# A change to a kernel

A Trainium2 kernel in raw Bass. Each change is traced through the code before it is run; then its result is given, and at the end why.

## The inputs

From the reference program:

~~~python
kernel_name = 'mk_xattn_ffn_d2_seqx_r8_12bbb5'
~~~

The reference program's inputs, by name, type and shape:

~~~text
x: float32 [4, 512, 128]
ctx_1024: float32 [4, 32, 128]
L0_xattn_ln_m_g: float32 [128]
L0_xattn_ln_m_b: float32 [128]
L0_xattn_ln_l_g: float32 [128]
L0_xattn_ln_l_b: float32 [128]
L0_xattn_Wq: float32 [128, 1024]
L0_xattn_Wkv: float32 [128, 2048]
L0_xattn_Wout: float32 [1024, 128]
L0_ffn_router_w: float32 [128, 8]
L0_ffn_router_b: float32 [8]
L0_ffn_w1: float32 [8, 128, 1024]
L0_ffn_w2: float32 [8, 512, 128]
L1_xattn_w_q: float32 [128, 128]
L1_xattn_w_kv: float32 [128, 16]
L1_xattn_w_concat: float32 [128, 128]
L1_ffn_Wr: float32 [128, 8]
L1_ffn_Wg: float32 [8, 128, 256]
L1_ffn_Wu: float32 [8, 128, 256]
L1_ffn_Wd: float32 [8, 256, 128]
~~~

## The kernel

This version passes the check below. Parts that the changes do not touch are left out, as marked.

~~~python
from contextlib import ExitStack
import concourse.bass as bass
from concourse import mybir
F32 = mybir.dt.float32
F32R = mybir.dt.float32r
I32 = mybir.dt.int32
U32 = mybir.dt.uint32
ALU = mybir.AluOpType
ACT = mybir.ActivationFunctionType
AX = mybir.AxisListType
P = 128
BANK = 512
EPS = 1e-5
class Steps:
    def __init__(self, sem, names):
        self.sem, self.names = sem, names
    def at(self, run, name):
        return self.sem, run * len(self.names) + self.names.index(name) + 1
def rounds(background, order, steps, lanes):
    for _ in range(steps):
        for job in background[:lanes]:
            try:
                name = next(job)
            except StopIteration:
                background.remove(job)
                continue
            if name is not None:
                order.append(name)
def build(nc, x, ctx, lnm_g, lnm_b, lnl_g, lnl_b, Wq, Wkv, Wout, rw, rb, w1, w2, cq, ckv, cc, Wr, Wg, Wu, Wd, out):
    B, S, D = x.shape
    M = ctx.shape[1]
    INNER = Wq.shape[1]
    DH = 64
    H = INNER // DH
    E = rw.shape[1]
    F_B = w2.shape[1]
    F_D = Wd.shape[1]
    HC = 16
    DC = D // HC
    TPB = S // P
    NT = B * TPB
    KT = S // P
    TOPS_OF = TPB + 1
    PAIRS = H // 2
    N = B * S
    ROW = D + 2
    TILES_B = (N - E) // P + E
    TILES_D = (2 * N - E) // P + E
    KNOWN = [(B - 1, B), (2, 3, B)]
    FIRST = [(0, *(-(-((w + 1) * k * S - E * (P - 1)) // P) - w for k in KNOWN[w][:-1])) for w in range(2)]
    EARLY = [FIRST[0][1], FIRST[1][1]]
    BEGUN = 2
    LAG = (1, 2)
    GROUP = 4
    RING = 12
    OTS = GROUP + 2
    ALL = B * PAIRS
    assert D == P and B * M == P and S == BANK and HC * M == BANK
    with ExitStack() as stack:
        def sb(name, *shape, dt=F32):
            return stack.enter_context(nc.sbuf_tensor(name, [P, *shape], dt))
        def sem(name):
            return stack.enter_context(nc.semaphore(name))
        X = sb("X", NT, D)
        NRM = sb("NRM", TPB, ROW)
        WC = sb("WC", 4, D)
        WKREP = WC[:, 3, :]
        CTX, CTXN, CT = (WC[:, i, :] for i in range(3))
        STATS = sb("STATS", B, TPB, 6)
        MV = sb("MV", B, TPB, 2)
        RSTD = sb("RSTD", B, TPB)
        NMR = sb("NMR", B, TPB)
        MINUS_HALF = sb("MINUS_HALF", TPB)
        IDENT = sb("IDENT", P)
        ONES = sb("ONES", P)
        GAINS = sb("GAINS", 4)
        GROWS = WC[0:4, 3, :]
        XT = sb("XT", S)
        CTH = sb("CTH", P, dt=F32R)
        CTL = sb("CTL", P, dt=F32R)
        CTRAW = sb("CTRAW", P)
        WOUT = sb("WOUT", PAIRS, D)
        KCH = sb("KCH", PAIRS, P, dt=F32R)
        KCF = sb("KCF", PAIRS, P)
        TOPS = sb("TOPS", TPB, 2, 2)
        TOPT = sb("TOPT", P + 16 * TPB)
        MINUS = sb("MINUS", P, dt=F32R)
        with ExitStack() as queries:
            QF = queries.enter_context(nc.sbuf_tensor("QF", [P, GROUP, S], F32))
            TOPROW = queries.enter_context(nc.sbuf_tensor("TOPROW", [P, GROUP, S], F32R))
        BIG = sb("BIG", 3, KT * INNER)
        V = BIG[:, 1:3, :].rearrange("p k (t n) -> p k t n", t=KT)
        VC = sb("VC", B, PAIRS // GROUP, P)
        PT = sb("PT", 4, KT, S)
        PTT = PT[:, :, :, :].rearrange("p a k n -> p (a k n)").rearrange("p (r t h n) -> p r t h n", r=2, t=KT, h=2)
        PTC = sb("PTC", 2, 2, S)
        WA = PT[:, 0:2, :, :].rearrange("p a k n -> p (a k n)")[:, 0:3 * INNER]
        PSUMS = sb("PSUMS", 2, 2, S)
        ROWS_F = sb("ROWS_F", GROUP + 1, 32)
        REC = sb("REC", S)
        RECS = sb("RECS", S, dt=F32R)
        SPREAD_F = PT[:, 2, 0, :].rearrange("p (a n) -> p a n", a=GROUP)
        MINUS_F = PT[:, 2, 1, 0:P]
        SPREAD = sb("SPREAD", GROUP, P, dt=F32R)
        OT = sb("OT", OTS, S)
        RW = sb("RW", 2, E)
        RB = sb("RB", E)
        RBT = RB[:, :].unsqueeze(1).broadcast_to([P, TPB, E])
        TIE = sb("TIE", TPB, E)
        ROUT = sb("ROUT", 2, 6, TPB, E)
        RSM = sb("RSM", 2, 8, TPB)
        PLACE = sb("PLACE", 2, 3, TPB, E)
        SLOT = sb("SLOT", 2, 2, TPB, dt=I32)
        RUN = sb("RUN", 2, NT + 1, E)
        LOWER = sb("LOWER", P)
        TOKEN = sb("TOKEN", 2 * NT)
        EMPTY = sb("EMPTY", ROW)
        LIST_ROWS = [E * N + TILES_B * P, E * N + TILES_D * P]
        NUMBERS = [sb(f"NUMBERS_{w}", LIST_ROWS[i] // P, dt=I32)[:, :] for i, w in enumerate("bd")]
        LIN = sb("LIN", E * NT)
        INCL = sb("INCL", E, E)
        TAB = sb("TAB", 4, E)
        ROW_OF = sb("ROW_OF", TILES_D, dt=I32)
        DONE = sb("DONE", E)
        NEXT = sb("NEXT", E)
        LINB = sb("LINB", TILES_D)
        W_OF = sb("W_OF", TILES_D, dt=I32)
        KREP = PT[:, 1, 0, 0:P]
        VREP = sb("VREP", B, DC)
        with ExitStack() as first:
            def sb1(name, *shape):
                return first.enter_context(nc.sbuf_tensor(name, [P, *shape], F32R))
            WH = sb1("WH", 3, INNER)
            WL = sb1("WL", 3, INNER)
            XTH = sb1("XTH", 2, S)
            XTL = sb1("XTL", 2, S)
            QH = sb1("QH", 2, S)
            QL = sb1("QL", 2, S)
            KH = sb1("KH", 2, S)
            KL = sb1("KL", 2, S)
        W2ALL = sb("W2ALL", E * F_B)
        SIL = sb("SIL", 3, BANK)
        XGT = sb("XGT", 3, P)
        XG = sb("XG", RING, ROW)
        PASSED = sb("PASSED", TILES_D, E)
        SHIFT = sb("SHIFT", TILES_D, E)
        HAS = sb("HAS", E, NT)
        TAB8 = sb("TAB8", E, E)
        LINROW = sb("LINROW", 2, TILES_D)
        WS = sb("WS", 4, BANK)
        YS = sb("YS", 8, P)
        CMASK = sb("CMASK", HC)
        CMASK4 = sb("CMASK4", 4)
        CTREP = PT[:, 0, 2, :].rearrange("p (b c k) -> p b c k", b=B, c=4)
        C_BUFS = PTC[:, :, :, :].rearrange("p a b n -> p (a b n)")
        KBD = C_BUFS[:, 0:B * P].rearrange("p (b h k) -> p b h k", b=B, h=4)
        TOPC = C_BUFS[:, BANK:2 * BANK].rearrange("p (t c n) -> p t c n", t=TPB, c=4)
        TOPROWC = C_BUFS[:, 2 * BANK:3 * BANK]
        MINUSC = C_BUFS[:, 3 * BANK:3 * BANK + P]
        VBD = C_BUFS[:, 3 * BANK + P:3 * BANK + P + B * 32].rearrange("p (b n) -> p b n", b=B)
        SUMBD = C_BUFS[:, 3 * BANK + P + B * 32:3 * BANK + P + (B + 1) * 32]
        PSUM = stack.enter_context(nc.psum_tensor("PSUM", [P, 8, BANK], F32))
        W1G, W1U = BIG[:, 0, :], BIG[:, 1, :]
        WGUALL = BIG[:, 0, :]
        WDALL = BIG[:, 1, 0:E * 2 * F_D]
        INTS = [PSUMS[:, 0, i, 0:E * NT].bitcast(I32) for i in range(2)]
        TOKEN_INTS = PSUMS[:, 0, 0, E * NT:E * NT + NT].bitcast(I32)
        NORMS = [BIG[:, 2, i * TPB * ROW:(i + 1) * TPB * ROW] for i in range(2 * B - 1)]
        NORM = [NORMS[b].rearrange("p (t n) -> p t n", t=TPB) for b in range(B)]
        NORM2 = [NORMS[B + b].rearrange("p (t n) -> p t n", t=TPB) for b in range(B - 1)] + [NRM[:, :, :]]
        FEAT = [OT[:, b, :] for b in range(B)]
        QT = [NORMS[b][:, 0:S] for b in range(B)]
        OC = PSUMS[:, :, 0, :]
        def dram(name, rows, width):
            return nc.dram_tensor(name, [rows, width], F32, kind="Internal").ap()
        LIST = [dram("lists_b", E * N + TILES_B * P, ROW), dram("lists_d", E * N + TILES_D * P, ROW)]
        RES = [dram("results_b", N + LIST_ROWS[0], D), dram("results_d", 2 * N + LIST_ROWS[1], D)]
# ... lines 178 to 190 left out
        CONST = Steps(sem("consts"), ["ident0", "ident", "half", "ones", "empty", "numbers", "topt", "minus0", "rows0", "spread0",
# ... lines 192 to 199 left out
        RUN_OF = {name: i for i, name in enumerate(runs)}
        LN = Steps(sem("ln"), ["stats", "aggr"])
        LNP = Steps(sem("ln_pool"), ["eps", "less", "rstd", "bias"])
        s_nrm = sem("normed")
        LNB = [Steps(sem(f"ln_{b}"), ["stats", "aggr"]) for b in range(B)]
        LNBP = [Steps(sem(f"ln_pool_{b}"), ["eps", "less", "rstd", "bias"]) for b in range(B)]
# ... lines 206 to 210 left out
        TURN_OF = {name: i + 1 for i, name in enumerate(turns)}
        s_tr = sem("lane_turned")
        CTD = Steps(sem("ctx_dve"), ["ct", "low", "raw"])
        s_cth = sem("ctx_high")
        XTD = Steps(sem("features_dve"), ["feat", "low"])
# ... lines 216 to 242 left out
        TABLES = Steps(sem("tables"), ["has", "used", "mul", "shift", "incl", "incl2", "passed", "moved", "row", "row_of",
                                       "exp", "w_of"])
        EARLY_TABLES = Steps(sem("early_tables"), ["has", "used", "mul", "shift", "incl", "incl2", "passed", "moved", "row",
                                                   "row_of", "exp", "w_of", "done", "next", "base"])
        MID_TABLES = Steps(sem("mid_tables"), EARLY_TABLES.names)
        s_tx, s_xt = sem("list_turned"), sem("list_kept")
        s_ws = sem("expert_weights_kept")
        s_gu, s_sil, s_hid = sem("gate_up"), sem("silu"), sem("hidden")
        s_dn, s_ysc = sem("down"), sem("scaled")
        CMASKS = Steps(sem("masks"), ["one", "from", "head", "topc", "minus0", "minus1", "minus2", "minus3", "minus4"])
        CD = Steps(sem("kv_dve"), ["wk", "ctrep", "krep", "vrep", "mask4"])
        CP = Steps(sem("kv_pe"), ["k", "v"])
        s_kb, s_vb = sem("kb"), sem("vb")
        s_taken = [sem("taken_b"), sem("taken_d")]
        CPP = [Steps(sem(f"c_pe{b}"), ["turn", "q", "top", "topturn", "scores", "sums", "pv", "made"]) for b in range(B)]
        CPA = [Steps(sem(f"c_act{b}"), ["feat", "q", "toprow", "exp0", "exp1"]) for b in range(B)]
        CPD = [Steps(sem(f"c_dve{b}"), ["top0", "top1", "rec", "normed"]) for b in range(B)]
        s_cadd = sem("c_added")
        TAKES_BANKS = {"values", "context_values", "qk", "top", "max_turn", "scores", "context_scores", "context_sums", "spread", "out", "a_turn", "r0_turn", "r0_logits", "r0_run"}
        ITERATION = (
# ... lines 263 to 265 left out
        def put(i, at, name, a):
            beside[i].setdefault(at, []).append((name, a))
# ... lines 268 to 309 left out
        for i in range(ALL):
            for at in ITERATION:
                if at[0] == "s":
                    order.append(("scores", (i, int(at[1]))))
                elif at in ("qk", "mt") and i + 1 < ALL:
                    order.append(("qk" if at == "qk" else "max_turn", i + 1))
                elif at[0] == "t" and i + 1 < ALL:
                    order.append(("top", (i + 1, int(at[1]))))
                elif at[0] == "p":
                    order += [("pv", (i - 1, int(at[1])))] if i else instead[int(at[1])]
                elif at == "rows" and i and i % 2 == 0:
                    order.append(("rows", i - 1))
                else:
# ... lines 323 to 329 left out
        rest += [("one_over", (last, c)) for c in range(1, 4)] + [("context_sums", (last, 1), 4, 2), ("context_add", (last, 1)),
                 ("e_tables", 2), ("masks", 0)]
        rest += [("kv", 0), ("kv_kept", 0), ("spread", GROUP * last, 0, 2), ("spread", GROUP * last + 2, 4, 2), ("ex", 0), ("ex", 1),
                 ("ek", 0), ("ek", 1), ("e_tables", 3), ("out", last, 0, 1), ("add", last), ("ew", 0), ("ew", 1), ("eg", 0), ("r0_stats", b),
                 ("r0_rstd", b), ("kv_spread", 0), ("es", 0), ("ew", 2), ("ex", 2), ("ek", 2), ("eg", 1), ("ed", 0), ("eg", 2), ("r0_out", b),
                 ("r0_turn", b, 4, 1), ("es", 1), ("r0_logits", b, 5, 1), ("r0_top", b), ("ew", 3), ("ed", 1), ("ex", 3), ("r0_hot", b),
                 ("ek", 3), ("r0_run", b, 4, 1), ("r0_slot", b), ("r0_send", b), ("table", 0), ("eg", 3), ("es", 2), ("ew", 4),
                 ("table", 1), ("ev", 0), ("ed", 2), ("table", 2), ("es", 3), ("ex", 4), ("ek", 4), ("table", 3),
                 ("ev", 1), ("eg", 4), ("table", 4), ("ev", 2), ("table", 5), ("es", 4), ("ed", 3),
                 ("ev", 3), ("ed", 4), ("ev", 4)]
        order_a, place, out_at, sums_at = [], 0, {}, {}
# ... lines 341 to 347 left out
        for name, a, *banks in rest:
            order_a.append((name, a, *(banks or (0, 0))))
            if name == "out":
                out_at[a] = order_a[-1][2]
            if name == "context_sums":
                sums_at[a] = order_a[-1][2]
        scored = [(name, a) for name, a, place, banks in order_a if name in ("scores", "context_scores")]
        SCORED = {step: i + 1 for i, step in enumerate(scored)}
        def scores_of(i):
            return SCORED["scores", (i, KT - 1)]
        def context_of(g):
            return SCORED["context_scores", g]
        order_c = [(step.rstrip("01234"), int(step[-1])) for step in (
            "c_stats0 c_scale0 c_norm0 c_stats1 c_scale1 c_feat0 c_stats2 c_scale2 c_norm1 c_q0 c_feat1 c_stats3 "
            "c_norm2 c_top0 c_q1 c_topturn0 c_scores0 c_feat2 c_top1 c_scale3 c_norm3 c_pv0 c_topturn1 c_scores1 "
            "c_feat3 c_proj0 r_stats0 r_scale0 c_pv1 c_q2 r_norm0 c_q3 c_top2 r_turn0 r_logits0 c_topturn2 r_hot0 "
            "r_rest0 c_proj1 r_stats1 c_scores2 r_scale1 r_norm1 r_run0 r_slot0 r_front0 c_top3 r_back0 c_pv2 r_turn1 "
            "c_topturn3 r_logits1 c_scores3 r_hot1 r_rest1 c_proj2 r_stats2 r_run1 r_slot1 r_scale2 c_pv3 r_norm2 "
            "r_turn2 r_front1 r_logits2 r_hot2 r_back1 r_rest2 c_proj3 r_stats3 r_run2 r_scale3 r_norm3 r_slot2 e_tables0 "
            "r_turn3 ew0 ew1 ew2 e_tables1 r_logits3 ex0 ex1 ek0 ek1 r_hot3 r_front2 eg0 ex2 eg1 r_rest3 r_back2 r_run3 es0 ew3 es1 "
            "ew4 ex3 r_slot3 r_front3 r_back3 eh0 ek2 eh1 ek3").split()]
        def rows_done(which, b):
            return s_sent[which][b % 2], 16 * TPB * (which + 1) * (b // 2 + 1)
        def over_e(v):
            return v.unsqueeze(2).broadcast_to([P, TPB, E])
        def stage(which):
            FF, tiles = (F_B, TILES_B) if which == 0 else (F_D, TILES_D)
            return FF, tiles, 0 if which == 0 else TILES_B
        def kept_weights(which, j, n):
            g = stage(which)[2] + j
            return WS[:, 2 * (g % 2) + n, :] if which == 0 else WS[:, g % 4, :]
        def tables_of(which, j):
            level = FIRST[which].index(j)
            steps = (EARLY_TABLES, MID_TABLES)[level] if level < len(FIRST[which]) - 1 else TABLES
            return steps, which if steps is not MID_TABLES else 0
        def table_made(which, j, name):
            steps, run = tables_of(which, j)
            return steps.at(run, name)
        def tile_banks(which, j):
            if which == 0:
                return (3 if j == 1 else 7, (2, 0)[j % 2], (6, 5)[j % 2]) if j < EARLY[0] else (6 + j % 2, (2, 0)[j % 2], 4 + j % 2)
            return (6, 5)[j % 2] if j < 4 else (7, 5)[j % 2], j % 3, (6, 4)[j % 2]
        def fetched(g):
            return s_x[g % 8], 16 * (g // 8 + 1)
        def scattered(g):
            return s_y[g % 8], 16 * (g // 8 + 1)
        def sync_program(sp):
            sp.dma_start(CTX, ctx.rearrange("b m d -> (b m) d")).then_inc(ld_ctx, 16)
            sp.dma_start(X[:, 0:TPB, :], x_v[:, 0]).then_inc(ld_x[0], 16)
            sp.dma_start(WA[:, INNER:2 * INNER], Wkv[:, 0:INNER]).then_inc(ld_wk, 16)
            for i, v in enumerate((lnl_g, lnl_b, lnm_g, lnm_b)):
# ... lines 399 to 429 left out
            for c in range(F_B // P):
                sp.dma_start(W2ALL[:, :].rearrange("p (e c n) -> p c e n", e=E, c=F_B // P)[:, c],
                             w2.rearrange("e (c p) n -> c p e n", p=P)[c]).then_inc(ld_w2, 16)
            def gates_of(first, end):
                sp.dma_start(W1G.rearrange("p (e n) -> p e n", e=E)[:, first:end, :],
                             w1[first:end, :, 0:F_B].rearrange("e p n -> p e n")).then_inc(ld_w1, 16)
            sp.wait_ge(s_sc, context_of(2 * B - 1))
            gates_of(0, E - 1)
            sp.wait_ge(s_sc, len(scored))
            gates_of(E - 1, E)
            for which in range(2):
# ... lines 441 to 476 left out
        def pool_program(pool):
# ... lines 478 to 488 left out
            def constants():
# ... lines 490 to 505 left out
                pool.affine_select(out=ROWS_F[:, GROUP, 0:GROUP], in_=ROWS_F[:, GROUP, 0:GROUP], compare_op=ALU.is_ge, fill=0.0,
                                   base=0, pattern=[[-M, GROUP]], channel_multiplier=1).then_inc(CONST.sem, 1)
                pool.wait_ge(*CONST.at(0, "rows_c1"))
                pool.affine_select(out=ROWS_F[:, GROUP, 0:GROUP], in_=ROWS_F[:, GROUP, 0:GROUP], compare_op=ALU.is_ge, fill=0.0,
                                   base=M - 1, pattern=[[M, GROUP]], channel_multiplier=-1).then_inc(CONST.sem, 1)
                pool.iota(TOKEN_INTS, [[S, B], [1, TPB]], base=0, channel_multiplier=TPB).then_inc(CONST.sem, 1)
                pool.iota(INTS[1][:, :], [[P, E * NT]], base=0, channel_multiplier=0).then_inc(CONST.sem, 1)
                for k in range(2):
                    pool.wait_ge(*CONST.at(0, f"spread{k}"))
# ... lines 515 to 548 left out
            def send(which, b, rows, parts):
                for k, t in parts:
                    pool.indirect_dma_start(
                        LIST[which], bass.IndirectOffsetOnAxis(ap=SLOT[:, b % 2, k, t:t + 1].bitcast(U32), axis=0),
                        rows[k][:, t, :], None).then_inc(s_sent[which][b % 2], 16)
            def scatter(which, j):
                g = stage(which)[2] + j
                pool.wait_ge(s_ysc, g + 1)
                pool.indirect_dma_start(
                    RES[which], bass.IndirectOffsetOnAxis(ap=XG[:, g % RING, D:D + 1].bitcast(U32), axis=0),
                    YS[:, g % 8, :], None).then_inc(s_y[g % 8], 16)
# ... lines 560 to 562 left out
            for name, a, place, banks in order_a:
# ... lines 564 to 582 left out
                elif name == "masks":
                    pool.wait_ge(s_sc, len(scored))
                    pool.memset(CMASK[:, :], 1.0).then_inc(CMASKS.sem, 1)
                    pool.wait_ge(*CMASKS.at(0, "one"))
# ... lines 587 to 628 left out
        def scalar_program(act):
            def normalise(run, j, src, dst, n, made=LNP, normed=s_nrm):
                act.wait_ge(*made.at(run, "bias"))
                for t in range(n):
                    last = act.activation(dst(t), src(t), ACT.Identity, scale=RSTD[:, j, t:t + 1], bias=NMR[:, j, t:t + 1])
                last.then_inc(normed, 1)
            def x_of(b):
                return lambda t: X[:, b * TPB + t, :]
            def nrm(t):
                return NRM[:, t, 0:D]
            normalise(RUN_OF["ctx"], 1, lambda t: CTX, lambda t: CTXN, 1)
            def round_weights(w, ld):
                act.wait_ge(ld, 16)
                act.activation(WH[:, w, :], WA[:, w * INNER:(w + 1) * INNER], ACT.Copy).then_inc(s_wh, 1)
            def round_context_keys(part):
                act.wait_ge(s_kc, part + 1)
                act.activation(KCH[:, part * GROUP:(part + 1) * GROUP, :].rearrange("p n m -> p (n m)"), PSUM[:, 7 - part, :],
                               ACT.Copy).then_inc(s_kch, 1)
            def keep_weights(which, j):
                FF, n_tiles, before = stage(which)
                g = before + j
                if j in FIRST[which]:
                    act.wait_ge(*table_made(which, j, "w_of"))
                if j == 0:
                    act.wait_ge(*((ld_w1, 48) if which == 0 else (ld_d1, 32)))
                if which == 1:
                    act.wait_ge(s_gu, max(g - 3, TILES_B))
                elif g >= 2:
                    act.wait_ge(s_gu, g - 1)
                n = 2 * FF // BANK
                at = act.value_load(W_OF[0:1, j:j + 1], min_val=0, max_val=(E - 1) * BANK)
                act.activation(WS[:, 2 * (g % 2):2 * (g % 2) + 2, :] if which == 0 else WS[:, g % 4:g % 4 + 1, :],
                               BIG[:, 0:n, bass.ds(at, BANK)], ACT.Copy).then_inc(s_ws, 1)
            def silu(which, j):
                FF, n_tiles, before = stage(which)
                g = before + j
                act.wait_ge(s_gu, g + 1)
                if g >= 3:
                    act.wait_ge(s_dn, g - 2)
                act.activation(SIL[:, g % 3, 0:FF], PSUM[:, tile_banks(which, j)[1], 0:FF], ACT.Silu).then_inc(s_sil, 1)
            def experts(which, first):
                n_tiles = stage(which)[1]
                ahead = (2, 3)[which]
                for j in range(first, first + ahead if which == 0 else first):
                    keep_weights(which, j)
                for j in range(first, n_tiles):
                    silu(which, j)
                    if j + ahead < n_tiles:
                        keep_weights(which, j + ahead)
            round_weights(1, ld_wk)
            act.wait_ge(*CTD.at(0, "ct"))
            act.activation(CTH[:, :], CT, ACT.Copy).then_inc(s_cth, 1)
            round_weights(0, ld_wq)
            normalise(RUN_OF["a", 0], 0, x_of(0), nrm, TPB)
            def split_features(b):
                k = b % 2
                act.wait_ge(*XTD.at(b, "feat"))
                if b >= 2:
                    act.wait_ge(s_qk, (b - 1) * PAIRS)
                    act.wait_ge(s_vp, (b - 1) * KT)
                act.activation(XTH[:, k, :], XT[:, :], ACT.Copy).then_inc(s_xth, 1)
# ... lines 690 to 694 left out
            for name, a, place, banks in order_a:
# ... lines 696 to 772 left out
                elif name == "r0_run":
                    act.wait_ge(*RD0.at(a, "diff"))
                    act.activation(ROUT[:, a % 2, 5], ROUT[:, a % 2, 4], ACT.Exp).then_inc(s_re0, 1)
                elif name == "es":
                    silu(0, a)
                elif name == "ew":
                    keep_weights(0, a)
            experts(0, EARLY[0])
            for name, a in order_c:
                if name == "c_norm":
# ... lines 783 to 805 left out
                    act.activation(FEAT[a], PSUM[:, 7, :], ACT.Copy).then_inc(RA1[a].sem, 1)
                    act.wait_ge(s_nrmb[a], 2)
                    act.activation(NORM2[a][:, :, 0:D], NORM[a][:, :, 0:D], ACT.Copy)
                    act.wait_ge(s_jp, 1)
                    act.activation(NORM[a][:, :, D].bitcast(I32), TOKEN[:, a * TPB:(a + 1) * TPB], ACT.Copy)
                    act.activation(NORM2[a][:, :, D].bitcast(I32), TOKEN[:, NT + a * TPB:NT + (a + 1) * TPB], ACT.Copy).then_inc(s_copied, 1)
                elif name == "r_rest":
                    act.wait_ge(*RD1[a].at(0, "diff"))
                    act.activation(RSM[:, a % 2, 3], RSM[:, a % 2, 2], ACT.Exp).then_inc(RA1[a].sem, 1)
                elif name == "ew":
                    keep_weights(1, a)
                elif name == "es":
                    silu(1, a)
            experts(1, BEGUN)
        def vector_program(dve):
            def x_of(b):
                return lambda t: X[:, b * TPB + t, :]
            def features(b, bank):
                dve.wait_ge(s_tr, TURN_OF["a", b])
                dve.wait_ge(s_gk, 1)
                if b > 0:
                    dve.wait_ge(s_xth, b)
                    dve.wait_ge(*XTD.at(b - 1, "low"))
                if b > 2:
                    dve.wait_ge(*RP0.at(b - 3, "logits"))
                dve.tensor_scalar(XT[:, :], PSUM[:, bank, :], GAINS[:, 0:1], GAINS[:, 1:2], ALU.mult, ALU.add).then_inc(XTD.sem, 1)
            def split_features(b):
                k = b % 2
                dve.wait_ge(s_xth, b + 1)
                dve.wait_ge(*XTD.at(b, "feat"))
                dve.tensor_tensor(XTL[:, k, :], XT[:, :], XTH[:, k, :].bitcast(F32), ALU.subtract).then_inc(XTD.sem, 1)
            def mean_and_variance(run, j, src, n, lane=LN, normed=s_nrm):
                if run:
                    dve.wait_ge(normed, run)
                for t in range(n):
                    last = dve.bn_stats(STATS[:, j, t, :], src(t))
                last.then_inc(lane.sem, 1)
                dve.wait_ge(*lane.at(run, "stats"))
                for t in range(n):
                    last = dve.bn_aggr(MV[:, j, t, :], STATS[:, j, t, :])
                last.then_inc(lane.sem, 1)
# ... lines 847 to 852 left out
            def rest_of_weights(w, nth):
                dve.wait_ge(s_wh, nth)
                dve.tensor_tensor(WL[:, w, :], WA[:, w * INNER:(w + 1) * INNER], WH[:, w, :].bitcast(F32), ALU.subtract).then_inc(s_wl, 1)
            def keep_context_keys(part):
                dve.wait_ge(s_kch, part + 1)
                dve.tensor_copy(KCF[:, part * GROUP:(part + 1) * GROUP, :].rearrange("p n m -> p (n m)"),
                                PSUM[:, 7 - part, :]).then_inc(s_kcf, 1)
            dve.wait_ge(s_tr, TURN_OF["ctx"])
            dve.wait_ge(s_gk, 1)
# ... lines 862 to 872 left out
            rest_of_weights(2, 3)
            def first_largest(steps, run, names, vals, top, hot, tmp, tmp2, part):
                if part == 0:
                    dve.tensor_reduce(top, vals, AX.X, ALU.max).then_inc(steps.sem, 1)
                    dve.wait_ge(*steps.at(run, names[0]))
                    dve.tensor_tensor(tmp, vals, over_e(top), ALU.is_equal).then_inc(steps.sem, 1)
                else:
# ... lines 880 to 885 left out
                    dve.tensor_tensor(hot, tmp, over_e(tmp2), ALU.is_equal).then_inc(steps.sem, 1)
            def route(which, step, b, steps, run, rows, bank):
                L, tmp, hot, hot2, L2, ex = (ROUT[:, b % 2, i] for i in range(6))
                top, top2, tmp2, sm, rc, rc2 = (RSM[:, b % 2, i] for i in range(6))
                place_f = RSM[:, b % 2, 6:7 + which]
                place, share = PLACE[:, b % 2, 0], PLACE[:, b % 2, 1:2 + which]
                def after(name):
                    dve.wait_ge(*steps.at(run, name))
                def tell(i):
                    i.then_inc(steps.sem, 1)
# ... lines 896 to 961 left out
            def add_to_x(b, bank, made, added, before):
                xb = X[:, b * TPB:(b + 1) * TPB, :]
                dve.wait_ge(*made)
                if before:
                    dve.wait_ge(*before)
                dve.tensor_tensor(xb, xb, PSUM[:, bank, :].rearrange("p (t n) -> p t n", t=TPB), ALU.add).then_inc(added, 1)
            def tables(which, level, part):
                first = FIRST[which][level]
                steps, run = tables_of(which, first)
# ... lines 971 to 978 left out
                def after(name):
                    dve.wait_ge(*steps.at(run, name))
                def tell(i):
                    i.then_inc(steps.sem, 1)
                if part == "used":
                    dve.wait_ge(s_lin, 1)
                    dve.wait_ge(*CONST.at(0, "incl"))
                    if level:
                        dve.wait_ge(*table_made(which, FIRST[which][level - 1], "base"))
                    elif which == 0:
                        dve.wait_ge(s_qk, ALL)
# ... lines 990 to 1000 left out
                    tell(dve.tensor_reduce(used, has, AX.X, ALU.add))
                elif part == "shift":
                    after("used")
                    tell(dve.tensor_tensor(TAB8[0:1, :, :], INCL[0:1, :, :], used.unsqueeze(1).broadcast_to([1, E, E]), ALU.mult))
# ... lines 1005 to 1009 left out
                    tell(dve.tensor_reduce(incl, TAB8[0:1, :, :], AX.X, ALU.add))
                elif part == "passed":
                    after("incl")
                    if level:
# ... lines 1014 to 1017 left out
                    tell(dve.tensor_tensor(pa, LIN[0:1, 0:n].unsqueeze(2).broadcast_to([1, n, E]),
                                           incl.unsqueeze(1).broadcast_to([1, n, E]), ALU.is_ge))
                elif part == "moved":
                    after("passed")
                    tell(dve.tensor_tensor(sh, pa, shift.unsqueeze(1).broadcast_to([1, n, E]), ALU.mult))
                    after("moved")
                    tell(dve.tensor_reduce(r, sh, AX.X, ALU.add))
                elif part == "rows":
                    after("row")
                    tell(dve.tensor_tensor(ROW_OF[0:1, first:first + n], r, LINB[0:1, 0:n] if level else LIN[0:1, 0:n], ALU.add))
                    tell(dve.tensor_reduce(c, pa, AX.X, ALU.add))
                elif part == "columns":
                    after("exp")
                    tell(dve.tensor_scalar(W_OF[0:1, first:first + n], c, float(E - 1), float(BANK), ALU.min, ALU.mult))
                else:
                    after("incl2")
                    if level:
                        tell(dve.scalar_tensor_tensor(out=DONE[0:1, :], in0=incl, scalar=float(n * P), in1=DONE[0:1, :],
                                                      op0=ALU.min, op1=ALU.add))
                    else:
                        tell(dve.tensor_scalar(DONE[0:1, :], incl, float(n * P), None, ALU.min))
                    after("done")
                    dve.wait_ge(*CONST.at(0, "next"))
                    tell(dve.scalar_tensor_tensor(out=NEXT[0:1, 0:E - 1], in0=DONE[0:1, 1:E], scalar=float(N), in1=DONE[0:1, 0:E - 1],
                                                  op0=ALU.add, op1=ALU.subtract))
                    tell(dve.tensor_scalar(LINB[0:1, 0:stage(which)[1] - end], LIN[0:1, 0:stage(which)[1] - end], DONE[0:1, 0:1], None, ALU.add))
            TABLE_PARTS = ("used", "shift", "passed", "moved", "rows", "columns")
            def keep_x(which, j):
                g = stage(which)[2] + j
                dve.wait_ge(s_tx, g + 1)
                if g >= 3:
                    dve.wait_ge(s_gu, g - 2)
                dve.tensor_copy(XGT[:, g % 3, :], PSUM[:, tile_banks(which, j)[0], 0:P]).then_inc(s_xt, 1)
            def gated(which, j):
                FF, n_tiles, before = stage(which)
                bank = tile_banks(which, j)[1]
                up = PSUM[:, bank + 1, :] if FF == BANK else PSUM[:, bank, FF:2 * FF]
                sl = SIL[:, (before + j) % 3, 0:FF]
                dve.wait_ge(s_sil, before + j + 1)
                dve.tensor_tensor(sl, sl, up, ALU.mult).then_inc(s_hid, 1)
            def scaled(which, j):
                g = stage(which)[2] + j
                dve.wait_ge(s_dn, g + 1)
                if g >= 8:
                    dve.wait_ge(*scattered(g - 8))
                dve.tensor_scalar(YS[:, g % 8, :], PSUM[:, tile_banks(which, j)[2], 0:D], XG[:, g % RING, D + 1:D + 2], None,
                                  ALU.mult).then_inc(s_ysc, 1)
            def experts(which, first):
                n_tiles = stage(which)[1]
                if which == 0:
                    keep_x(which, first)
                    keep_x(which, first + 1)
                for j in range(first, n_tiles + LAG[which]):
                    if which == 1 and j - first < len(TABLE_PARTS):
                        tables(which, 2, TABLE_PARTS[j - first])
                    if j < n_tiles:
                        gated(which, j)
                    if j + 2 < n_tiles:
                        keep_x(which, j + 2)
                    if which == 1 or j >= first + LAG[which]:
                        scaled(which, j - LAG[which])
            for name, a, place, banks in order_a:
                if name == "context_kept":
                    keep_context_keys(a)
                elif name == "counters":
                    dve.wait_ge(*CONST.at(0, "iota2"))
                    dve.tensor_scalar(TOKEN[:, NT:2 * NT], TOKEN_INTS, float(N), None, ALU.add)
                    dve.tensor_copy(TOKEN[:, 0:NT], TOKEN_INTS).then_inc(s_jp, 1)
                    dve.wait_ge(*CONST.at(0, "iota1"))
# ... lines 1087 to 1093 left out
                elif name == "top":
                    i, c = a
                    dve.wait_ge(s_top, TOPS_OF * i + c + 1)
                    if i and c == 0:
                        dve.wait_ge(s_comb, i)
                    if c < TPB:
# ... lines 1100 to 1112 left out
                elif name == "one_over":
# ... lines 1114 to 1120 left out
                    if c == 3:
                        if g == 2 * B - 1:
                            tables(0, 0, "rows")
                        dve.wait_ge(s_rech, g + 1)
                        dve.wait_ge(s_rec, 4 * (g + 1))
# ... lines 1126 to 1179 left out
                elif name == "kv_kept":
# ... lines 1181 to 1184 left out
                    dve.tensor_reduce(CMASK4[:, :], CMASK[:, :].rearrange("p (c h) -> p h c", c=4), AX.X, ALU.add).then_inc(CD.sem, 1)
            experts(0, EARLY[0])
            def take_back(which, k, b):
                xb = X[:, b * TPB:(b + 1) * TPB, :]
                dve.wait_ge(s_back[k][b], 32 if which == 1 and k == 0 else 16)
                if k:
                    dve.wait_ge(s_taken[which], b + 1)
                else:
                    dve.wait_ge(*((s_add, 2 * (b + 1)) if which == 0 else (s_cadd, b + 1)))
                dve.tensor_tensor(xb, xb, PT[:, 2 * k, b, :].rearrange("p (t n) -> p t n", t=TPB), ALU.add).then_inc(s_taken[which], 1)
            for name, a in order_c:
# ... lines 1196 to 1225 left out
                    route(1, "logits", a, RD1[a], 0, [NORM[a], NORM2[a]], 7)
                    route(1, "top", a, RD1[a], 0, [NORM[a], NORM2[a]], 7)
                elif name in ("r_hot", "r_rest", "r_slot"):
                    route(1, name[2:], a, RD1[a], 0, [NORM[a], NORM2[a]], 7)
                elif name == "r_run":
                    route(1, "run", a, RD1[a], 0, [NORM[a], NORM2[a]], 7)
                elif name == "e_tables":
                    for part in TABLE_PARTS + ("done",):
                        tables(1, a, part)
                elif name == "ek":
                    keep_x(1, a)
                elif name == "eh":
                    gated(1, a)
            experts(1, BEGUN)
            for k in range(2):
                for b in range(B):
                    take_back(1, k, b)
        def tensor_program(pe):
            free = {i: None for i in range(8)}
            def claim(*banks):
                for bank in banks:
                    if free[bank]:
                        pe.wait_ge(*free[bank])
            def release(banks, by):
                for bank in banks:
                    free[bank] = by
            def turned(bank, src, n, done):
                claim(bank)
                for t in range(n):
                    last = pe.transpose(PSUM[:, bank, t * P:(t + 1) * P], src(t), IDENT[:, :])
                last.then_inc(done, 1)
            def three(dst, aH, aL, bH, bL):
                pe.matmul(dst, aH, bH, start=True, stop=False)
                pe.matmul(dst, aH, bL, start=False, stop=False)
                return pe.matmul(dst, aL, bH, start=False, stop=True)
            def keep_busy(bank, n):
                claim(bank)
                for _ in range(n):
                    pe.matmul(PSUM[:, bank, :], MINUS[:, :], SPREAD[:, :, :], start=True, stop=True)
            column = [{}, {}]
            def read_column(which, j):
                column[which][j] = pe.value_load(W_OF[0:1, j:j + 1], min_val=0, max_val=(E - 1) * BANK)
            def turn_x(which, j):
                g = stage(which)[2] + j
                bank = tile_banks(which, j)[0]
                pe.wait_ge(*fetched(g))
                claim(bank)
                if j in FIRST[which]:
                    pe.wait_ge(*table_made(which, j, "w_of"))
                    read_column(which, j)
                pe.transpose(PSUM[:, bank, 0:P], XG[:, g % RING, 0:D], IDENT[:, :]).then_inc(s_tx, 1)
                free[bank] = s_xt, g + 1
            def gate_up(which, j):
                FF, n_tiles, before = stage(which)
                g = before + j
                bank = tile_banks(which, j)[1]
                both = (bank, bank + 1) if FF == BANK else (bank,)
                pe.wait_ge(s_xt, g + 1)
                claim(*both)
                pe.wait_ge(s_ws, g + 1)
                for f in range(2 * FF // P):
                    n, c = divmod(f * P, BANK)
                    last = pe.matmul(PSUM[:, bank + n, c:c + P], kept_weights(which, j, n)[:, c:c + P], XGT[:, g % 3, :], start=True, stop=True)
                if j + 1 < n_tiles and j + 1 not in FIRST[which]:
                    read_column(which, j + 1)
                last.then_inc(s_gu, 1)
                release(both, (s_hid, g + 1))
            def down(which, j):
                FF, n_tiles, before = stage(which)
                g, NF = before + j, FF // P
                bank = tile_banks(which, j)[2]
                weights = W2ALL[:, :] if which == 0 else WDALL
                if j == 0:
                    pe.wait_ge(ld_w2 if which == 0 else ld_d2, 16 * NF)
                pe.wait_ge(s_hid, g + 1)
                claim(bank)
                for f in range(NF):
                    last = pe.matmul(PSUM[:, bank, 0:D], SIL[:, g % 3, f * P:(f + 1) * P],
                                     weights[:, f * D:][:, bass.ds(column[which][j], D)], start=f == 0, stop=f == NF - 1)
                last.then_inc(s_dn, 1)
                free[bank] = s_ysc, g + 1
            def experts(which, first):
                n_tiles = stage(which)[1]
                if which == 0:
                    turn_x(which, first)
                    turn_x(which, first + 1)
                for j in range(first, n_tiles + LAG[which]):
                    if j < n_tiles:
                        gate_up(which, j)
                    if j + 2 < n_tiles:
                        turn_x(which, j + 2)
                    if which == 1 or j >= first + LAG[which]:
                        down(which, j - LAG[which])
            pe.wait_ge(*CONST.at(0, "ident"))
            pe.wait_ge(ld_g, 64)
            pe.transpose(PSUM[:, 4, 0:4], GROWS, IDENT[0:4, 0:4]).then_inc(s_gt, 1)
            free[4] = s_gk, 1
            pe.wait_ge(s_nrm, RUN_OF["ctx"] + 1)
            turned(7, lambda t: CTXN, 1, s_tr)
            free[7] = CTD.at(0, "ct")
            pe.wait_ge(ld_ctx, 16)
            turned(5, lambda t: CTX, 1, s_tr)
            free[5] = CTD.at(0, "raw")
            def turn_nrm(run, bank, free_by):
                pe.wait_ge(s_nrm, run + 1)
                turned(bank, lambda t: NRM[:, t, 0:D], TPB, s_tr)
                free[bank] = free_by
            def context_keys(part):
                claim(7 - part)
                for pr in range(part * GROUP, (part + 1) * GROUP):
                    c = slice(pr * P, (pr + 1) * P)
                    last = three(PSUM[:, 7 - part, pr % GROUP * P:(pr % GROUP + 1) * P], WH[:, 1, c], WL[:, 1, c], CTH[:, :], CTL[:, :])
                last.then_inc(s_kc, 1)
                free[7 - part] = s_kcf, part + 1
            pe.wait_ge(s_cth, 1)
            pe.wait_ge(*CTD.at(0, "low"))
# ... lines 1342 to 1344 left out
            for name, a, place, banks in order_a:
# ... lines 1346 to 1363 left out
                elif name == "context_values":
                    for b in range(B):
                        ctx_b = slice(b * M, (b + 1) * M)
                        for step, weights in enumerate((WH, WL)):
                            for p in range(GROUP):
                                last = pe.matmul(
                                    PSUM[p * M:(p + 1) * M, place + b // 2, b % 2 * 2 * P:(b % 2 + 1) * 2 * P].rearrange("p (g n) -> p g n", g=2),
                                    CT[:, ctx_b], weights[:, 2, :].bitcast(F32).rearrange("p (g q n) -> p g q n", g=2, q=GROUP)[:, :, p, :],
                                    start=step == 0, stop=step == 1)
                    last.then_inc(s_vctx, 1)
                    release(mine, (s_vc, 1))
# ... lines 1375 to 1561 left out
            for name, a in order_c:
# ... lines 1563 to 1589 left out
                elif name == "c_scores":
                    claim(0, 1, 2, 3)
                    if a == 0:
                        pe.wait_ge(*CMASKS.at(0, "minus4"))
                    for step in range(2):
                        if step:
                            pe.wait_ge(*CPA[a].at(0, "toprow"))
                        for c in range(4):
                            r = slice(32 * c, 32 * c + 32)
                            last = pe.matmul(PSUM[:, c, :], (KBD[r, a, :, :], MINUSC[r, :])[step], (QT[a][r, :], TOPROWC[r, :])[step],
                                             start=step == 0, stop=step == 1)
                    last.then_inc(CPP[a].sem, 1)
                    free[0] = free[1] = CPA[a].at(0, "exp0")
# ... lines 1603 to 1630 left out
                    last.then_inc(RP1[a].sem, 1)
                    free[7] = RD1[a].at(0, "logits")
                elif name == "r_run":
                    pe.wait_ge(*RD1[a].at(0, "both"))
                    claim(7)
                    both = ROUT[:, a % 2, 5]
                    pe.matmul(PSUM[:, 7, 0:TPB * E], LOWER[:, :], both, start=True, stop=True)
                    pe.matmul(PSUM[:, 7, TPB * E:2 * TPB * E], ONES[:, :], both, start=True, stop=True).then_inc(RP1[a].sem, 1)
                    free[7] = RD1[a].at(0, "place")
                elif name == "ex":
                    turn_x(1, a)
                elif name == "eg":
                    gate_up(1, a)
            experts(1, BEGUN)
        with nc.Block() as block:
            @block.sync
            def _(eng):
                sync_program(eng)
            @block.gpsimd
            def _(eng):
                pool_program(eng)
            @block.scalar
            def _(eng):
                scalar_program(eng)
            @block.vector
            def _(eng):
                vector_program(eng)
            @block.tensor
            def _(eng):
                tensor_program(eng)
_INS = ['x', 'ctx_1024', 'L0_xattn_ln_m_g', 'L0_xattn_ln_m_b', 'L0_xattn_ln_l_g', 'L0_xattn_ln_l_b', 'L0_xattn_Wq',
        'L0_xattn_Wkv', 'L0_xattn_Wout', 'L0_ffn_router_w', 'L0_ffn_router_b', 'L0_ffn_w1', 'L0_ffn_w2', 'L1_xattn_w_q',
        'L1_xattn_w_kv', 'L1_xattn_w_concat', 'L1_ffn_Wr', 'L1_ffn_Wg', 'L1_ffn_Wu', 'L1_ffn_Wd']
def kernel(**inputs):
# ... lines 1665 to 1670 left out
    for name in _INS:
        a = _np.ascontiguousarray(inputs[name])
        arrays[f"in_{name}"] = a
        args.append(nc.dram_tensor(f"in_{name}", a.shape, _mybir.dt.from_np(a.dtype), kind="ExternalInput").ap())
    shape = _np.shape(inputs["x"])
    args.append(nc.dram_tensor("out_x", shape, _mybir.dt.float32, kind="ExternalOutput").ap())
    build(nc, *args)
    return _run(nc, [arrays], core_ids=[0]).results[0]["out_x"]
~~~

## The check

Each version is built for the chip and then run in the instruction-level simulator with its race detector on. The run must end, and the outputs must be finite and agree with the reference within bounds. A version can fail by a data race, a semaphore race, a deadlock, NaN or inf, wrong values, a read of memory that it has not written, or a refusal by the build. The simulator fills memory that was never written with NaN and refuses most reads of bytes that still belong to an earlier tile.

## Change 1, to the kernel above

~~~diff
--- before.py
+++ after.py
@@ -49,7 +49,6 @@
     KNOWN = [(B - 1, B), (2, 3, B)]
     FIRST = [(0, *(-(-((w + 1) * k * S - E * (P - 1)) // P) - w for k in KNOWN[w][:-1])) for w in range(2)]
     EARLY = [FIRST[0][1], FIRST[1][1]]
-    BEGUN = 2
     LAG = (1, 2)
     GROUP = 4
     RING = 12
@@ -357,15 +356,14 @@
             return SCORED["scores", (i, KT - 1)]
         def context_of(g):
             return SCORED["context_scores", g]
-        order_c = [(step.rstrip("01234"), int(step[-1])) for step in (
+        order_c = [(step.rstrip("0123"), int(step[-1])) for step in (
             "c_stats0 c_scale0 c_norm0 c_stats1 c_scale1 c_feat0 c_stats2 c_scale2 c_norm1 c_q0 c_feat1 c_stats3 "
             "c_norm2 c_top0 c_q1 c_topturn0 c_scores0 c_feat2 c_top1 c_scale3 c_norm3 c_pv0 c_topturn1 c_scores1 "
             "c_feat3 c_proj0 r_stats0 r_scale0 c_pv1 c_q2 r_norm0 c_q3 c_top2 r_turn0 r_logits0 c_topturn2 r_hot0 "
             "r_rest0 c_proj1 r_stats1 c_scores2 r_scale1 r_norm1 r_run0 r_slot0 r_front0 c_top3 r_back0 c_pv2 r_turn1 "
             "c_topturn3 r_logits1 c_scores3 r_hot1 r_rest1 c_proj2 r_stats2 r_run1 r_slot1 r_scale2 c_pv3 r_norm2 "
             "r_turn2 r_front1 r_logits2 r_hot2 r_back1 r_rest2 c_proj3 r_stats3 r_run2 r_scale3 r_norm3 r_slot2 e_tables0 "
-            "r_turn3 ew0 ew1 ew2 e_tables1 r_logits3 ex0 ex1 ek0 ek1 r_hot3 r_front2 eg0 ex2 eg1 r_rest3 r_back2 r_run3 es0 ew3 es1 "
-            "ew4 ex3 r_slot3 r_front3 r_back3 eh0 ek2 eh1 ek3").split()]
+            "r_turn3 r_logits3 r_hot3 r_front2 r_rest3 r_back2 r_run3 r_slot3 r_front3 r_back3").split()]
         def rows_done(which, b):
             return s_sent[which][b % 2], 16 * TPB * (which + 1) * (b // 2 + 1)
         def over_e(v):
@@ -386,7 +384,7 @@
         def tile_banks(which, j):
             if which == 0:
                 return (3 if j == 1 else 7, (2, 0)[j % 2], (6, 5)[j % 2]) if j < EARLY[0] else (6 + j % 2, (2, 0)[j % 2], 4 + j % 2)
-            return (6, 5)[j % 2] if j < 4 else (7, 5)[j % 2], j % 3, (6, 4)[j % 2]
+            return (6, 5)[j] if j < 2 else (7, 5)[j % 2], j % 3, (6, 4)[j % 2]
         def fetched(g):
             return s_x[g % 8], 16 * (g // 8 + 1)
         def scattered(g):
@@ -669,7 +667,7 @@
             def experts(which, first):
                 n_tiles = stage(which)[1]
                 ahead = (2, 3)[which]
-                for j in range(first, first + ahead if which == 0 else first):
+                for j in range(first, first + ahead):
                     keep_weights(which, j)
                 for j in range(first, n_tiles):
                     silu(which, j)
@@ -812,11 +810,7 @@
                 elif name == "r_rest":
                     act.wait_ge(*RD1[a].at(0, "diff"))
                     act.activation(RSM[:, a % 2, 3], RSM[:, a % 2, 2], ACT.Exp).then_inc(RA1[a].sem, 1)
-                elif name == "ew":
-                    keep_weights(1, a)
-                elif name == "es":
-                    silu(1, a)
-            experts(1, BEGUN)
+            experts(1, 0)
         def vector_program(dve):
             def x_of(b):
                 return lambda t: X[:, b * TPB + t, :]
@@ -1064,17 +1058,16 @@
                                   ALU.mult).then_inc(s_ysc, 1)
             def experts(which, first):
                 n_tiles = stage(which)[1]
-                if which == 0:
-                    keep_x(which, first)
-                    keep_x(which, first + 1)
+                keep_x(which, first)
+                keep_x(which, first + 1)
                 for j in range(first, n_tiles + LAG[which]):
-                    if which == 1 and j - first < len(TABLE_PARTS):
-                        tables(which, 2, TABLE_PARTS[j - first])
+                    if which == 1 and j < 2 * len(TABLE_PARTS):
+                        tables(which, 1 + j // len(TABLE_PARTS), TABLE_PARTS[j % len(TABLE_PARTS)])
                     if j < n_tiles:
                         gated(which, j)
                     if j + 2 < n_tiles:
                         keep_x(which, j + 2)
-                    if which == 1 or j >= first + LAG[which]:
+                    if j >= first + LAG[which]:
                         scaled(which, j - LAG[which])
             for name, a, place, banks in order_a:
                 if name == "context_kept":
@@ -1232,11 +1225,7 @@
                 elif name == "e_tables":
                     for part in TABLE_PARTS + ("done",):
                         tables(1, a, part)
-                elif name == "ek":
-                    keep_x(1, a)
-                elif name == "eh":
-                    gated(1, a)
-            experts(1, BEGUN)
+            experts(1, 0)
             for k in range(2):
                 for b in range(B):
                     take_back(1, k, b)
@@ -1306,15 +1295,14 @@
                 free[bank] = s_ysc, g + 1
             def experts(which, first):
                 n_tiles = stage(which)[1]
-                if which == 0:
-                    turn_x(which, first)
-                    turn_x(which, first + 1)
+                turn_x(which, first)
+                turn_x(which, first + 1)
                 for j in range(first, n_tiles + LAG[which]):
                     if j < n_tiles:
                         gate_up(which, j)
                     if j + 2 < n_tiles:
                         turn_x(which, j + 2)
-                    if which == 1 or j >= first + LAG[which]:
+                    if j >= first + LAG[which]:
                         down(which, j - LAG[which])
             pe.wait_ge(*CONST.at(0, "ident"))
             pe.wait_ge(ld_g, 64)
@@ -1637,11 +1625,7 @@
                     pe.matmul(PSUM[:, 7, 0:TPB * E], LOWER[:, :], both, start=True, stop=True)
                     pe.matmul(PSUM[:, 7, TPB * E:2 * TPB * E], ONES[:, :], both, start=True, stop=True).then_inc(RP1[a].sem, 1)
                     free[7] = RD1[a].at(0, "place")
-                elif name == "ex":
-                    turn_x(1, a)
-                elif name == "eg":
-                    gate_up(1, a)
-            experts(1, BEGUN)
+            experts(1, 0)
         with nc.Block() as block:
             @block.sync
             def _(eng):
~~~

### Trace

1. Hunks in order.
   - `BEGUN` removed. It was used in the three `experts(1, BEGUN)` calls.
   - `order_c`: stripping uses "0123". `e_tables1` and all `ew`, `ex`, `ek`, `eg`, `es`, `eh` steps are removed; `e_tables0` stays.
   - `tile_banks(1, j)`: the turn bank is 6, 5 for j<2 (before, j<4), then 7, 5.
   - ACT `experts`: a prologue of `ahead` `keep_weights` for both stages (WS, `s_ws`); the `ew`/`es` branches go; `experts(1, 0)`.
   - DVE `experts`: a prologue of two `keep_x` for both stages (XGT, `s_xt`). Tables of stage 1 come from `tables(which, 1 + j // 6, TABLE_PARTS[j % 6])` for j<12. `scaled` runs only from first+LAG. The `ek`/`eh` branches go; `experts(1, 0)`.
   - PE `experts`: a prologue of two `turn_x`, `down` only from first+LAG, branches gone, `experts(1, 0)`.

2. Constants. `HC * M == BANK` gives M=32 and `B * M == P` gives B=4; S=512. `keep_weights` slices 512 columns at up to (E-1)*512 from BIG rows of 4*INNER. E=8 with INNER=1024 fits, and it is checked by EARLY[0] = ceil((3*512-1016)/128) = 5, which matches the `ew 0..4` of `rest`. Stage 1: `FIRST[1]` has entries for k=2 and k=3. These are ceil((2048-1016)/128)-1 = 9-1 = 8 and ceil((3072-1016)/128)-1 = 17-1 = 16. So FIRST[1] = (0, 8, 16), TILES_B = 15+8 = 23, TILES_D = 31+8 = 39.

3. Names in `order_c`. With the expert steps gone, no remaining name ends in 4, so `rstrip("0123")` gives the right pairs. `BEGUN` has no printed use left. The new `order_c` names are a subset of the old ones. Closed.

4. Do the trips of PE and DVE match in stage 1? PE: turn 0, turn 1, then j=0: gate_up 0, turn 2; j=1: gate_up 1, turn 3; j=2: gate_up 2, turn 4, down 0. DVE: keep 0, keep 1, then gated 0, keep 2; gated 1, keep 3; gated 2, keep 4, scaled 0. Last trips: j=39, 40 do only down/scaled 37 and 38. The counts are equal: 39 each of `s_tx`, `s_xt`, `s_gu`, `s_hid`, `s_dn`, `s_ysc`. The column of tile 0 is read by `turn_x(1,0)`, since 0 is in FIRST; column 1 is read in `gate_up(1,0)`. Closed by those lines.

5. PSUM banks. Turn banks: tile 0 in 6, 1 in 5, 2 in 7, 3 in 5, 4 in 7. Gate_up banks are 0, 1, 2. Down banks are 6, 4, 6, 4. Does down 0 in bank 6 meet the turn of tile 0? `free[bank] = s_xt, g + 1` is claimed before it. Does turn 2 in bank 7 meet the router? `free[7] = RD1[a].at(0, "place")` for a=3 is claimed. From tile 3 on each gate_up claims `s_hid`, which DVE raises after `s_sil`, so both readers of the bank are finished; tiles 0 to 2 claim the `exp0` and `exp1` of `c_scores3`. Closed.

6. WS slots on ACT. Prologue: keep 0, 1, 2 (g=23, 24, 25), each waiting `max(g - 3, TILES_B)` = 23, so every stage 0 matmul has read its weights. Slots are 3, 0, 1. After silu 0, keep 3 (g=26, slot 2) waits 23. After silu 1, keep 4 (g=27, slot 3) waits `s_gu` 24, which is gate_up of g=23. All `s_ws` increments come from ACT in order, and PE waits `s_ws` g+1. Closed.

7. XGT and SIL. `keep_x` for g=26 waits `s_gu` 24, which frees slot 26%3 = 23%3. `silu` waits `s_dn` g-2. For silu 3 (g=26) this needs 24 downs, so down 0 of stage 1; PE issues it at j=2, before gate_up 3. No cycle there.

8. Level 0 tables of stage 1. `e_tables0` runs `TABLE_PARTS + ("done",)` on EARLY_TABLES, run 1, so all 15 increments up to "base" are made. Level 1 starts at j=0 in DVE `experts`: "used" waits `table_made(1, 0, "base")`, which is EARLY_TABLES 30. Met, given run 0 from stage 0's `e_tables`; a "done" there is in left-out lines, and the changed code does not touch it.

9. Level 1 parts: j=0 used, 1 shift, 2 passed, 3 moved, 4 rows, 5 columns, each issued before `gated(1, j)`. `tables_of(1, 8)` gives level 1 < 2, hence MID_TABLES, run 0. Increments by name are has, used, mul, shift, incl, incl2, passed, moved, row, row_of, exp, w_of. MID_TABLES is at 12 after j=5. Is tile 8's column in time? PE `turn_x(1, 8)` at j=6 waits MID "w_of" = 12, and ACT `keep_weights(1, 8)` after silu 5 waits the same. DVE reaches 12 at j=5 without needing either. Closed.

10. Level 2 starts at j=6: `tables(1, 1 + 6 // 6, "used")` = `tables(1, 2, "used")`. The lines are `if level:` then `dve.wait_ge(*table_made(which, FIRST[which][level - 1], "base"))`. FIRST[1][1] = 8, so the wait is `MID_TABLES.at(0, "base")` with value 15, "base" being the fifteenth name. Who raises 13, 14 and 15? Only the `else` branch of `tables`, with `DONE`, `NEXT` and `LINB`, does so, and it is reached with part "done". For level 1 that call was `tables(1, a, part)` under `e_tables1`, now removed. `TABLE_PARTS` has six entries and no "done", and the new expression never passes it.

11. Could another call supply it? MID_TABLES is picked only for level 1 where FIRST has three entries; FIRST[0] = (0, 5) has two, so stage 0 never uses it. Some lines of `tables` are left out (971-978, 990-1000, 1005-1009, 1014-1017). The twelve names up to `w_of` belong to the six parts, and the three after it are told in the printed final branch. A wait at 12 for 15 therefore stays unmet, and DVE itself would have to issue the missing part later in its own stream.

12. Consequence. DVE stops before `gated(1, 6)`. PE stops where it needs `s_hid` of tile 6 or `s_xt` of tile 8. `take_back(1, ...)` never runs, so the output never comes. The cycle does not depend on timing.

13. Does something fail sooner? Stage 1 trips 0 to 5 use orderings closed in steps 4 to 9. Tables level 1 writes PASSED, SHIFT and TAB8 after EARLY "base", on the same engine and behind explicit waits. Gathers of tiles 0 to 7 need only level 0 tables; the sync lines are left out and unchanged.

14. Weighing. The certain fault is the missing "done" part of level 1, met at DVE trip j=6 of the last expert stage on every schedule. No earlier race stands out. The forecast is a deadlock on the `mid_tables` semaphore, at 12 against 15.

Verdict before the run: it deadlocks (chance of passing: 2 in 100).

### Result

The version deadlocked.

~~~text
DeadlockException: Deadlock detected!
simulate(): machine quiescent with 5 timeline(s) still parked — deadlock:
  Core 0: DVE is stuck at I-6069 (EventSemaphore, just before kernel.py:993): mid_tables (Sem224) is 12 and must be >= 15. Everything found on this core that adds to it has run; DVE I-6057 (TensorScalarPtr, kernel.py:1025) is the last in program order.
  Core 0: PL is stuck at I-1976 (RegisterMove, just before kernel.py:555): scaled (Sem232) is 27 and must be >= 28. DVE I-6080 (TensorScalarPtr, kernel.py:1057) would add 1, but comes 7 instructions after I-6069, where DVE is stuck; 34 more instructions would add to it.
  Core 0: SP is stuck at I-737 (EventSemaphore, just before kernel.py:450): tables (Sem222) is 12 and must be >= 22. DVE I-6070 (TensorTensor, kernel.py:993) would add 1, but comes 1 instruction after I-6069, where DVE is stuck; 11 more instructions would add to it.
  Core 0: PE is stuck at I-12175 (EventSemaphore, just before kernel.py:1277): list_kept (Sem226) is 31 and must be >= 32. DVE I-6077 (TensorCopy, kernel.py:1044) would add 1, but comes 5 instructions after I-6069, where DVE is stuck; 30 more instructions would add to it.
  Core 0: ACT is stuck at I-3730 (EventSemaphore, just before kernel.py:666): gate_up (Sem228) is 31 and must be >= 32. PE I-12179 (Matmult, kernel.py:1277) would add 1, but comes 4 instructions after I-12175, where PE is stuck; 30 more instructions would add to it.
~~~

## Trying a fix

Step 10 of the trace names this fault: DVE I-6069 waits for mid_tables 15 and holds 12, because no call passes "done" for level 1. The other four parked engines wait behind DVE. The repair must issue that part before "used" of level 2.

~~~diff
--- before.py
+++ after.py
@@ -1062,4 +1062,6 @@
                 keep_x(which, first + 1)
                 for j in range(first, n_tiles + LAG[which]):
+                    if which == 1 and j == len(TABLE_PARTS):
+                        tables(which, 1, "done")
                     if which == 1 and j < 2 * len(TABLE_PARTS):
                         tables(which, 1 + j // len(TABLE_PARTS), TABLE_PARTS[j % len(TABLE_PARTS)])
~~~

At j=6 the added call makes increments 13, 14 and 15 of `mid_tables`, just before level 2 waits for 15. Level 1 has by then read `LINB`, and the wait for "done" follows its twelve increments, so overwriting `LINB` is ordered. Level 2 still ends at j=11, before tile 16 needs its column at j=14. The remaining risk is a fault in trips 6 to 40, which the first run never reached, or in left-out sync lines. Chance of passing: 88 in 100.

The patched version passed the check.

The run confirms that the missing part was the whole fault under this check: the loop now ends and the outputs agree. This cures the fault and gives up none of the change; the patched version was not run on a chip. The forecast is wrong that "the first run never reached" trips 6 to 40: PE finished trips 6 and 7 and parked in trip 8, and only DVE was held in trip 6. The remark on the sync lines rested on left-out code.

## Why change 1 failed

A level of tables may start only when the level before it has made "base". The six `TABLE_PARTS` end at "w_of"; "done", "next" and "base" come only from the final `else` branch of `tables`. Before the change, `TABLE_PARTS + ("done",)` under `e_tables1` ran that branch for level 1 ahead of `experts`, whose loop issued level 2 alone.

The code settles the chip: no instruction makes the missing increments, so a chip would hang too (not run).

The trace in hindsight. Step 10 decided it, with step 11 showing that no other call selects `MID_TABLES`. Step 12 left open whether PE stops at `s_hid` of tile 6 or `s_xt` of tile 8; the result settles it as `s_xt` of tile 8. Its word "cycle" is wrong: DVE waits for increments that no instruction makes, and the other engines wait behind it. Step 8 took stage 0's "done" call on trust from left-out lines, and step 13 did so for the sync gathers. The message shows DVE past the level 1 tables, which supports step 8's wait of 30. Step 11 inferred the left-out lines of `tables`; the message agrees that nothing further adds to the semaphore. The pass of the patched version bears out steps 4 to 7, which covered the new order of the expert trips.

To carry over. When staged calls are merged into one indexed loop, list every part that the removed calls passed, including an extra one appended outside the tuple. Then, for each wait of a later level, check that the increments which can be made without passing that wait reach its value; the final count alone does not show this.
